# Second attention: exp tiles summed in six uneven groups with rescheduled DVE side work and PE sum matmuls, and the score-bound threshold raised to 60

A Trainium2 kernel in raw Bass, reviewed for correctness before it was run.

## The reference

~~~python
import numpy as np
import jax
import jax.numpy as jnp
def _softmax(x, axis=-1):
    return jax.nn.softmax(x, axis=axis)
def _gelu(x):
    return jax.nn.gelu(x, approximate=True)
def _silu(x):
    return jax.nn.silu(x)
def _sigmoid(x):
    return jax.nn.sigmoid(x)
def _layernorm(x, axis=-1, eps=1e-5):
    m = jnp.mean(x, axis=axis, keepdims=True)
    v = jnp.var(x, axis=axis, keepdims=True)
    return (x - m) / jnp.sqrt(v + eps)
def _scatter_add(tgt, idx, src, axis=0):
    return tgt.at[idx].add(src)
def _segment_sum(src, seg, n):
    return jax.ops.segment_sum(src, seg, n)
kernel_name = 'mk_conv_attn_hybrid_d2_conv_nhwc128_09f3d7'
def setup_inputs(seed: int = 0):
    np.random.seed(seed)
    _w = jnp.asarray
    def _rec_inputs():
        import jax
        import jax.numpy as jnp
        _gk = jax.random.key(seed)
        x = -0.0005207 + 1.001 * jax.random.normal(jax.random.fold_in(_gk, 1), (4, 64, 64, 128), jnp.float32)
        return x
    x = _rec_inputs()
    def _L0_conv_setup():
        import jax, jax.numpy as jnp
        import numpy as np
        NUM_HEAD = 8
        def conv_same(x, w, b):
            return jax.lax.conv_general_dilated(x, w, window_strides=(1, 1), padding='SAME', dimension_numbers=('NHWC', 'HWIO', 'NHWC')) + b
        def _gated_resnet(x, W1, b1, W2, b2, Wq, bq, Wk, bk, Wv, bv, W3, b3):
            B, H, W, C = x.shape
            c1 = conv_same(jax.nn.elu(x), W1, b1)
            c2 = conv_same(c1, W2, b2)
            a, b = jnp.split(c2, 2, axis=-1)
            c3 = a * jax.nn.sigmoid(b)
            N = H * W
            f = c3.reshape(B, N, C)
            q = f @ Wq + bq
            k = f @ Wk + bk
            v = f @ Wv + bv
            scale = jnp.float32(np.sqrt(C // 8))
            dot = jnp.einsum('bnd,bmd->bnm', q, k) / scale
            mask = jnp.tril(jnp.ones((N, N), jnp.float32), -1)
            dot = dot - (1.0 - mask) * 10000000000.0
            dot = dot - jnp.max(dot, axis=-1, keepdims=True)
            e = jnp.exp(dot) * mask
            probs = e / (jnp.sum(e, axis=-1, keepdims=True) + 1e-10)
            atten = jnp.einsum('bnm,bmd->bnd', probs, v)
            multihead = jnp.tile(atten, (1, 1, NUM_HEAD)).reshape(B, H, W, -1)
            mh = multihead @ W3 + b3
            c3 = c3 + mh.reshape(B, H, W, C)
            return x + c3
        key = jax.random.key(seed)
        ks = jax.random.split(key, 8)
        B, H, W, C = (4, 64, 64, 128)
        DQK, DV = (4, 16)
        s = 0.02
        return {'x': jax.random.normal(ks[0], (B, H, W, C), dtype=jnp.float32), 'W1': jax.random.normal(ks[1], (3, 3, C, C), dtype=jnp.float32) * s, 'b1': jnp.zeros((C,), jnp.float32), 'W2': jax.random.normal(ks[2], (3, 3, C, 2 * C), dtype=jnp.float32) * s, 'b2': jnp.zeros((2 * C,), jnp.float32), 'Wq': jax.random.normal(ks[3], (C, DQK), dtype=jnp.float32) * s, 'bq': jnp.zeros((DQK,), jnp.float32), 'Wk': jax.random.normal(ks[4], (C, DQK), dtype=jnp.float32) * s, 'bk': jnp.zeros((DQK,), jnp.float32), 'Wv': jax.random.normal(ks[5], (C, DV), dtype=jnp.float32) * s, 'bv': jnp.zeros((DV,), jnp.float32), 'W3': jax.random.normal(ks[6], (NUM_HEAD * DV, C), dtype=jnp.float32) * s, 'b3': jnp.zeros((C,), jnp.float32)}
    _L0_conv_all = _L0_conv_setup()
    _L0_conv_in = {k: v for k, v in _L0_conv_all.items() if k in ('W1', 'b1', 'W2', 'b2', 'Wq', 'bq', 'Wk', 'bk', 'Wv', 'bv', 'W3', 'b3', )}
    del _L0_conv_all
    def _L1_attn_setup():
        import jax, jax.numpy as jnp
        import numpy as np
        E = 128
        H = 4
        D = E // H
        key = jax.random.key(seed)
        ks = jax.random.split(key, 5)
        b, n = (4, 4096)
        x = jax.random.normal(ks[0], (b, n, E), dtype=jnp.float32)
        W_qkv = jax.random.normal(ks[1], (E, 3 * E), dtype=jnp.float32) * (1.0 / np.sqrt(E))
        b_qkv = jax.random.normal(ks[2], (3 * E,), dtype=jnp.float32) * 0.01
        W_proj = jax.random.normal(ks[3], (E, E), dtype=jnp.float32) * (1.0 / np.sqrt(E))
        b_proj = jax.random.normal(ks[4], (E,), dtype=jnp.float32) * 0.01
        return {'x': x, 'W_qkv': W_qkv, 'b_qkv': b_qkv, 'W_proj': W_proj, 'b_proj': b_proj}
    _L1_attn_all = _L1_attn_setup()
    _L1_attn_in = {k: v for k, v in _L1_attn_all.items() if k in ('W_qkv', 'b_qkv', 'W_proj', 'b_proj', )}
    del _L1_attn_all
    def _L1_ffn_setup():
        import jax, jax.numpy as jnp
        import numpy as np
        B, N, D, C, E, K = (8, 8192, 128, 128, 8, 2)
        key = jax.random.key(seed)
        k0, k1, k2 = jax.random.split(key, 3)
        x = jax.random.normal(k0, (B, N, D), dtype=jnp.float32)
        router_w = jax.random.normal(k1, (D, E), dtype=jnp.float32) * 0.05
        router_b = jnp.zeros((E,), dtype=jnp.float32)
        expert_w = jax.random.normal(k2, (E, D, C), dtype=jnp.float32) * (1.0 / np.sqrt(D))
        expert_b = jnp.zeros((E, C), dtype=jnp.float32)
        return {'x': x, 'router_w': router_w, 'router_b': router_b, 'expert_w': expert_w, 'expert_b': expert_b}
    _L1_ffn_all = _L1_ffn_setup()
    _L1_ffn_in = {k: v for k, v in _L1_ffn_all.items() if k in ('router_w', 'router_b', 'expert_w', 'expert_b', )}
    del _L1_ffn_all
    return {
        "x": x,
        "L0_conv_W1": _L0_conv_in["W1"],
        "L0_conv_b1": _L0_conv_in["b1"],
        "L0_conv_W2": _L0_conv_in["W2"],
        "L0_conv_b2": _L0_conv_in["b2"],
        "L0_conv_Wq": _L0_conv_in["Wq"],
        "L0_conv_bq": _L0_conv_in["bq"],
        "L0_conv_Wk": _L0_conv_in["Wk"],
        "L0_conv_bk": _L0_conv_in["bk"],
        "L0_conv_Wv": _L0_conv_in["Wv"],
        "L0_conv_bv": _L0_conv_in["bv"],
        "L0_conv_W3": _L0_conv_in["W3"],
        "L0_conv_b3": _L0_conv_in["b3"],
        "L1_attn_W_qkv": _L1_attn_in["W_qkv"],
        "L1_attn_b_qkv": _L1_attn_in["b_qkv"],
        "L1_attn_W_proj": _L1_attn_in["W_proj"],
        "L1_attn_b_proj": _L1_attn_in["b_proj"],
        "L1_ffn_router_w": _L1_ffn_in["router_w"],
        "L1_ffn_router_b": _L1_ffn_in["router_b"],
        "L1_ffn_expert_w": _L1_ffn_in["expert_w"],
        "L1_ffn_expert_b": _L1_ffn_in["expert_b"],
    }
def reference(x, L0_conv_W1, L0_conv_b1, L0_conv_W2, L0_conv_b2, L0_conv_Wq, L0_conv_bq, L0_conv_Wk, L0_conv_bk, L0_conv_Wv, L0_conv_bv, L0_conv_W3, L0_conv_b3, L1_attn_W_qkv, L1_attn_b_qkv, L1_attn_W_proj, L1_attn_b_proj, L1_ffn_router_w, L1_ffn_router_b, L1_ffn_expert_w, L1_ffn_expert_b):
    import jax
    import jax.numpy as jnp
    def _L0_conv_ref(x, W1, b1, W2, b2, Wq, bq, Wk, bk, Wv, bv, W3, b3):
        import jax, jax.numpy as jnp
        import numpy as np
        NUM_HEAD = 8
        def conv_same(x, w, b):
            return jax.lax.conv_general_dilated(x, w, window_strides=(1, 1), padding='SAME', dimension_numbers=('NHWC', 'HWIO', 'NHWC')) + b
        def _gated_resnet(x, W1, b1, W2, b2, Wq, bq, Wk, bk, Wv, bv, W3, b3):
            B, H, W, C = x.shape
            c1 = conv_same(jax.nn.elu(x), W1, b1)
            c2 = conv_same(c1, W2, b2)
            a, b = jnp.split(c2, 2, axis=-1)
            c3 = a * jax.nn.sigmoid(b)
            N = H * W
            f = c3.reshape(B, N, C)
            q = f @ Wq + bq
            k = f @ Wk + bk
            v = f @ Wv + bv
            scale = jnp.float32(np.sqrt(C // 8))
            dot = jnp.einsum('bnd,bmd->bnm', q, k) / scale
            mask = jnp.tril(jnp.ones((N, N), jnp.float32), -1)
            dot = dot - (1.0 - mask) * 10000000000.0
            dot = dot - jnp.max(dot, axis=-1, keepdims=True)
            e = jnp.exp(dot) * mask
            probs = e / (jnp.sum(e, axis=-1, keepdims=True) + 1e-10)
            atten = jnp.einsum('bnm,bmd->bnd', probs, v)
            multihead = jnp.tile(atten, (1, 1, NUM_HEAD)).reshape(B, H, W, -1)
            mh = multihead @ W3 + b3
            c3 = c3 + mh.reshape(B, H, W, C)
            return x + c3
        return _gated_resnet(x, W1, b1, W2, b2, Wq, bq, Wk, bk, Wv, bv, W3, b3)
    def _L1_attn_ref(x, W_qkv, b_qkv, W_proj, b_proj):
        import jax, jax.numpy as jnp
        import numpy as np
        E = 128
        H = 4
        D = E // H
        b, n, e = x.shape
        qkv = (x @ W_qkv + b_qkv).reshape(b, n, H, D, 3)
        qkv = jnp.transpose(qkv, (4, 0, 2, 1, 3))
        q, k, v = (qkv[0], qkv[1], qkv[2])
        scale = 1.0 / np.float32(np.sqrt(e))
        scores = jnp.einsum('bhnd,bhmd->bhnm', q, k) * scale
        att = jax.nn.softmax(scores, axis=-1)
        out = jnp.einsum('bhnm,bhmd->bhnd', att, v)
        out = jnp.transpose(out, (0, 2, 1, 3)).reshape(b, n, e)
        return out @ W_proj + b_proj
    def _L1_ffn_ref(x, router_w, router_b, expert_w, expert_b):
        import jax, jax.numpy as jnp
        import numpy as np
        B, N, D, C, E, K = (8, 8192, 128, 128, 8, 2)
        router_probs = jax.nn.softmax(x @ router_w + router_b, axis=-1)
        top_p, top_i = jax.lax.top_k(router_probs, K)
        top_p = top_p / jnp.sum(top_p, axis=-1, keepdims=True)
        expert_out = jnp.einsum('bnd,edc->bnec', x, expert_w) + expert_b
        gathered = jnp.take_along_axis(expert_out, top_i[..., None], axis=2)
        return jnp.einsum('bnk,bnkc->bnc', top_p, gathered)
    def _gn(v, G=32, eps=1e-5):
        B_, H_, W_, C_ = v.shape
        g = v.reshape(B_, H_, W_, G, C_ // G)
        m = jnp.mean(g, axis=(1, 2, 4), keepdims=True)
        s = jnp.var(g, axis=(1, 2, 4), keepdims=True)
        return ((g - m) / jnp.sqrt(s + eps)).reshape(v.shape)
    def _ln_c(v, eps=1e-6):
        m = jnp.mean(v, axis=-1, keepdims=True)
        s = jnp.var(v, axis=-1, keepdims=True)
        return (v - m) / jnp.sqrt(s + eps)
    def _ln_t(v, eps=1e-5):
        m = jnp.mean(v, axis=-1, keepdims=True)
        s = jnp.var(v, axis=-1, keepdims=True)
        return (v - m) / jnp.sqrt(s + eps)
    def _to_tokens(v):
        B_, H_, W_, C_ = v.shape
        return v.reshape(B_, H_ * W_, C_)
    def _from_tokens(t, like):
        return t.reshape(like.shape)
    x = _L0_conv_ref(x, L0_conv_W1, L0_conv_b1, L0_conv_W2, L0_conv_b2, L0_conv_Wq, L0_conv_bq, L0_conv_Wk, L0_conv_bk, L0_conv_Wv, L0_conv_bv, L0_conv_W3, L0_conv_b3)
    t = _to_tokens(x)
    t = t + _L1_attn_ref(_ln_t(t), L1_attn_W_qkv, L1_attn_b_qkv, L1_attn_W_proj, L1_attn_b_proj)
    t = t + _L1_ffn_ref(_ln_t(t), L1_ffn_router_w, L1_ffn_router_b, L1_ffn_expert_w, L1_ffn_expert_b)
    x = _from_tokens(t, x)
    return x
_drawn_inputs = setup_inputs
def setup_inputs(seed=0):
    import zlib
    import numpy as np
    out = dict(_drawn_inputs(seed))
    spreads = {'L0_conv_b1': (0.0, 0.1),
     'L0_conv_b2': (0.0, 0.1),
     'L0_conv_bq': (0.0, 2.0),
     'L0_conv_bk': (0.0, 2.0),
     'L0_conv_bv': (0.0, 0.1),
     'L0_conv_b3': (0.0, 0.1),
     'L1_ffn_router_b': (0.0, 0.1),
     'L1_ffn_expert_b': (0.0, 0.1)}
    factors = {'L0_conv_Wq': 64.0, 'L0_conv_Wk': 55.28}
    for name, (base, spread) in spreads.items():
        noise = np.random.default_rng([zlib.crc32(name.encode()), seed]).standard_normal(out[name].shape)
        drawn = base * np.exp(spread * noise) if base else spread * noise
        out[name] = jnp.asarray(drawn.astype(out[name].dtype))
    for name, factor in factors.items():
        out[name] = (out[name] * factor).astype(out[name].dtype)
    return out
~~~

## The kernel before

This version passed the check below.

Parts that the change does not touch are left out, as marked.

~~~python
from contextlib import ExitStack
import concourse.bass as bass
from concourse import mybir
ALU = mybir.AluOpType
ACT = mybir.ActivationFunctionType
F32 = mybir.dt.float32
F32R = mybir.dt.float32r
I32 = mybir.dt.int32
AX_X = mybir.AxisListType.X
P = 128
IMG = 64
PAD = IMG + 2
N = IMG * IMG
B = 4
T = N // P
CH = 512
J = N // CH
CT = CH // P
ROWS = CH // IMG
H, D = 4, 32
DQK, DV = 4, 16
E = 8
RING = 4
GROUP = 4
SAFE = -1.0
C_ID, C_TRI, C_TRI0, C_DEN, C_MASK, C_HEAD, C_DESC, C_COLS = 0, 128, 640, 768, 769, 771, 775, 783
def constants():
    import numpy as np
    c = np.zeros((P, C_COLS), np.float32)
    p = np.arange(P)
    c[:, C_ID:C_ID + P] = np.eye(P)
    tri = np.where(p[None, :] < p[:, None], 0.0, -4.0e10)
    c[:, C_TRI + CH - P:C_TRI + CH] = tri
    c[:, C_TRI0:C_TRI0 + P] = tri
    c[0, C_TRI0] = 0.0
    c[DV::32, C_DEN] = 1.0
    c[0:16, C_MASK] = [(r // DQK) % 2 for r in range(16)]
    c[0:16, C_MASK + 1] = [r // (2 * DQK) for r in range(16)]
    c[p, C_HEAD + p // D] = 1.0
    c[:, C_DESC:C_DESC + E] = np.arange(E, 0, -1)
    return c
PAIRS0 = sum(2 * (j + 1) for j in range(J))
TILES0 = sum(CT * (j + 1) for j in range(J))
QUADS0 = PAIRS0 // 2
STEPS = 71
LOOPS = J // 2 - 1
HALF = N // 2
SUMS1 = (GROUP - 1) * T // GROUP
GROUPS1 = T // GROUP
FIRST, LAST = 0, J - 1
Q_AT = J // 2 - 1
F_STEPS = J * (3 + CT * (E // 2))
ENGINES = 5
def conv_hybrid_kernel(nc, a, consts, out):
    with ExitStack() as ctx:
        def sb(name, shape, dt=F32):
            return ctx.enter_context(nc.sbuf_tensor(name, shape, dt))
        def sem(name):
            return ctx.enter_context(nc.semaphore(name))
        ps = ctx.enter_context(nc.psum_tensor("ps", [P, 8, CH], F32))
        con = sb("con", [P, C_COLS])
        b1 = sb("b1", [P, 1])
        b2 = sb("b2", [P, 2])
        b2h = sb("b2h", [P, 1])
        wq0 = sb("wq0", [P, 16])
        wk0 = sb("wk0", [P, 16])
        wv0 = sb("wv0", [P, DV])
        bqk0 = sb("bqk0", [16, 2])
        bqk0m = sb("bqk0m", [16, 2])
        bv0 = sb("bv0", [P, DV])
        w3 = sb("w3", [P, P + 1])
        b3 = sb("b3", [P, P])
        rden0 = sb("rden0", [P, CT])
        wqkv = sb("wqkv", [P, 3 * P])
        bqkv = sb("bqkv", [P, 3])
        bqkv_abs = sb("bqkv_abs", [P, 3])
        bqkv_row = sb("bqkv_row", [P, 3 * P])
        wproj = sb("wproj", [P, P])
        bproj = sb("bproj", [P, P])
        rw = sb("rw", [P, E])
# ... lines 81 to 84 left out
        xt = sb("xt", [P, T, P])
        prob = sb("prob", [P, RING, H, CH])
        psum4 = sb("psum4", [P, H, CH])
        w3all = psum4[:, 0:2, :].rearrange("p a b -> p (a b)").rearrange("p (h c) -> p h c", c=P)
        work = sb("work", [P, 4, CH])
        mv = sb("mv", [P, T, 2])
# ... lines 91 to 99 left out
        xhT = sb("xhT", [P, N])
        ring = prob[:, :, :, :].rearrange("p r h c -> p (r h c)")
        xin = ring[:, 0:N].rearrange("p (t c) -> p t c", c=P)
        gates = psum4[:, 1:3, :].rearrange("p a b -> p (a b)").rearrange("p (t w) -> p t w", w=32)
        scaled = ring[:, N:2 * N].rearrange("p (u e n) -> p u e n", u=2, e=E // 2)
        kparts = ring.rearrange("p (f s n) -> p f s n", f=2, s=2)
        early = ExitStack()
        def sbe(name, shape, dt=F32):
            return early.enter_context(nc.sbuf_tensor(name, shape, dt))
# ... lines 109 to 185 left out
        s_s1 = sem("scores1")
        s_e1 = sem("exp1_done")
        s_pv1 = sem("pv1_done")
        s_sum = sem("group_sums")
        s_dg = sem("group_sums_used")
        s_o1 = sem("attention_out")
        s_dc = sem("den1_inverted")
# ... lines 193 to 239 left out
        PREP = 3
        def ws(s):
            return wqkv[:, :].rearrange("p (c s) -> p s c", s=3)[:, s, :]
        def inner(padded, j, dy=1, dx=1):
            return padded[:, ROWS * j + dy:ROWS * j + dy + ROWS, dx:dx + IMG]
        def rows(ap):
            return ap.rearrange("p (r w) -> p r w", w=IMG)
        def kpart(j, part):
            at = CH * (j % (J // 2))
            return kparts[:, 2 * j // J, part, at:at + CH]
        def pair_of(j, i):
            return j * (j + 1) + i
        block = ctx.enter_context(nc.Block())
        @block.sync
        def _(sp):
# ... lines 255 to 268 left out
            def batch(b, last):
# ... lines 270 to 282 left out
                stack_queries(b, J - 1, 1)
                if not last:
                    sp.wait_ge(s_t1, b * J + J)
                    sp.sem_inc(s_none, 1)
# ... lines 287 to 300 left out
        def _(pool):
# ... lines 302 to 320 left out
            with pool.Fori(0, B) as b:
# ... lines 322 to 328 left out
                for j in range(J):
                    for i in range(CT):
                        n = pair_of(j, 2 * j + i // 2)
                        pool.wait_ge(s_e0, b * PAIRS0 + n + 1)
                        pool.sem_inc(s_none, 1)
                        tile = prob[:, n % RING, i % 2, 0:(i + 1) * P]
                        pool.affine_select(out=tile, in_=tile, pattern=[[1, (i + 1) * P]],
                                           compare_op=ALU.is_gt, fill=0.0, base=-P * i,
# ... lines 337 to 367 left out
        def _(act):
            act.wait_ge(s_prep, PREP)
            act.sem_inc(s_e1, 2)
            act.sem_inc(s_batch, 1)
            with act.Fori(0, B) as b:
# ... lines 373 to 410 left out
                for j in range(J):
                    for i in range(2 * (j + 1)):
                        n = pair_of(j, i)
                        act.wait_ge(s_s0, b * PAIRS0 + n + 1)
                        if n >= RING:
                            act.wait_ge(s_pv0, b * QUADS0 + (n - RING) // 2 + 1)
                        bank = 2 + 2 * (n % 2)
                        act.activation(prob[:, n % RING, 0:2, :], ps[:, bank:bank + 2, :], ACT.Exp,
                                       scale=0.25).then_inc(s_e0, 1)
                        if i == 1 and j:
                            keep_acc0(j - 1)
                keep_acc0(J - 1)
                def deviations(k):
                    act.wait_ge(s_var, b * 2 + k + 1)
                    act.activation(rstd[:, :], rstd[:, :], ACT.Sqrt).then_inc(s_sqrt, 1)
                def keep_normalised(k, j):
                    act.wait_ge(s_xhT, b * (2 * J) + k * J + j + 1)
                    act.activation(xhT[:, CH * j:CH * j + CH], ps[:, j % 2, :], ACT.Copy).then_inc(s_xhs, 1)
                def k_high(j):
                    act.wait_ge(s_absk, b * J + j + 1)
                    act.activation(kpart(j, 0).bitcast(F32R), ps[:, 3 + 4 * (j % 2), :], ACT.Identity,
                                   bias=bqkv[:, 1:2]).then_inc(s_khi, 1)
                def q_high(c, u):
                    act.wait_ge(s_qp, b * J + (c + 1))
                    act.sem_inc(s_none, 1)
                    act.activation(hi[:, u, :], ps[:, 4 + 2 * u, :], ACT.Identity, bias=bqkv[:, 0:1]).then_inc(s_qhi, 1)
                deviations(0)
                for j in range(J):
                    keep_normalised(0, j)
                    if j:
                        k_high(j - 1)
                        if j - 1 == Q_AT:
                            q_high(FIRST, 0)
                k_high(J - 1)
                def chunk(c, u):
                    C = b * J + c
                    for kt in range(T):
                        act.wait_ge(s_pv1, C * T + (kt + 1))
                        act.wait_ge(s_sum, C * SUMS1 + (3 * (kt // GROUP) + (1, 1, 2, 3)[kt % GROUP]))
                        if c is FIRST and kt in (0, 2):
                            act.wait_ge(s_kst[kt // 2], b * 192 + 192)
                        for h2 in range(2):
                            act.wait_ge(s_s1, C * (2 * T) + (2 * kt + h2 + 1))
                            act.activation(prob[:, kt % RING, 2 * h2:2 * h2 + 2, :], ps[:, 2 * h2:2 * h2 + 2, :],
                                           ACT.Exp, scale=float(P) ** -0.5).then_inc(s_e1, 1)
                        if kt == 22 and c is not LAST:
                            q_high(c + 1, 1 - u)
                chunk(FIRST, 0)
                with act.Fori(0, LOOPS) as i:
                    chunk(i * 2 + 1, 1)
                    chunk(i * 2 + 2, 0)
                chunk(LAST, 1)
                act.wait_ge(s_t1, b * J + J)
                deviations(1)
                for j in range(J):
                    keep_normalised(1, j)
                act.wait_ge(s_rexpi, b + 1)
                act.sem_inc(s_none, 1)
                act.activation(work[:, 0, 0:T * E], work[:, 0, 0:T * E], ACT.Exp).then_inc(s_rexp, 1)
                act.wait_ge(s_gT, b + 1)
                act.activation(work[:, 1, :], ps[:, 3, :], ACT.Copy)
                act.activation(psum4[:, 0, :], ps[:, 4, :], ACT.Copy).then_inc(s_gTs, 1)
                act.wait_ge(s_gTs, b + 1)
                for t in range(T):
                    j, at = t // CT, P * (t % CT)
                    act.wait_ge(s_y, b * T + t + 1)
                    if j >= 2 and t % CT == 0:
                        act.wait_ge(s_r, b * J + j - 1)
                    for e in range(E // 2):
                        last = act.activation(scaled[:, j % 2, e, at:at + P], ps[:, 2 * (t % 3) + 1, P * e:P * e + P],
                                              ACT.Identity, scale=gates[:, t, E // 2 + e:E // 2 + e + 1])
                    last.then_inc(s_ys, 1)
                act.wait_ge(s_ys, b * T + T)
                act.sem_inc(s_batch, 1)
        @block.vector
        def _(dve):
            steps = [0]
            def step(ins, base):
                steps[0] += 1
                ins.then_inc(s_v, 1)
                dve.wait_ge(s_v, base + steps[0])
            dve.memset(ones32[:, :], 1.0).then_inc(s_prep, 1)
            dve.wait_ge(s_w, 16 * len(weight_loads))
            dve.tensor_copy(w3[:, P:P + 1], con[:, C_DEN:C_DEN + 1])
            dve.tensor_reduce(w3[:, 0:P], w3all[:, :, :].rearrange("p h c -> p c h"), AX_X, ALU.add)
            dve.tensor_scalar(b2h[:, :], b2[:, 1:2], 0.5, None, ALU.mult)
            dve.scalar_tensor_tensor(bqkv_abs[:, :], bqkv[:, :], -1.0, bqkv[:, :], ALU.mult, ALU.max).then_inc(s_prep, 1)
            dve.tensor_tensor(bqk0m[:, :], bqk0[:, :], con[0:16, C_MASK:C_MASK + 2], ALU.mult).then_inc(s_prep, 1)
            dve.wait_ge(s_prep, PREP)
            dve.sem_inc(s_sum, 3)
            dve.sem_inc(s_batch, 1)
            with dve.Fori(0, B) as b:
                vb = b * STEPS
                dve.wait_ge(s_batch, b * ENGINES + ENGINES)
                dve.sem_inc(s_none, 1)
                def elu_min(j):
                    dve.wait_ge(s_xT, b * J + j + 1)
                    dve.tensor_scalar(work[:, j % 2, :], ps[:, j % 2, :], 0.0, None, ALU.min).then_inc(s_min, 1)
                dve.wait_ge(s_border, b * 7 + 1)
                elu_min(0)
                for j in range(J):
                    if j + 1 < J:
                        elu_min(j + 1)
                    dve.wait_ge(s_eexp, b * J + j + 1)
                    dve.scalar_tensor_tensor(inner(c0, j), rows(work[:, 2 + j % 2, :]), -1.0,
                                             rows(ps[:, j % 2, :]), ALU.add, ALU.max).then_inc(s_elu, 1)
                def gated(j):
                    dve.wait_ge(s_tanh, b * J + j + 1)
                    gate = work[:, j % 2, :]
                    step(dve.tensor_scalar(gate, gate, 0.5, 0.5, ALU.mult, ALU.add), vb)
                    dve.scalar_tensor_tensor(c3[:, j, :], ps[:, 4 + j % 2, :], b2[:, 0:1], gate,
                                             ALU.add, ALU.mult).then_inc(s_c3, 1)
                def split0(j):
                    dve.wait_ge(s_hm0, b * J + j + 1)
                    for s, dst in enumerate((q0, k0)):
                        last = dve.scalar_tensor_tensor(dst[0:16, j, :], ps[0:16, s, :], bqk0[:, s:s + 1],
# ... lines 527 to 539 left out
                def max_tiles(j):
                    for qt in range(CT):
                        for c in range(j + 1):
# ... lines 543 to 545 left out
                            if c < j:
                                ins = dve.tensor_reduce(mx[:, qt, c:c + 1], ps[:, m % 2, :], AX_X, ALU.max)
                            else:
                                dve.sem_inc(s_none, 1)
                                w = (qt + 1) * P
                                mask = con[:, C_TRI0:C_TRI0 + P] if j == qt == 0 else con[:, C_TRI + CH - w:C_TRI + CH]
                                ins = dve.tensor_tensor_reduce(out=ps[:, m % 2, 0:w], in0=ps[:, m % 2, 0:w], in1=mask,
                                                               scale=1.0, scalar=-3.0e38, op0=ALU.add, op1=ALU.max,
                                                               accum_out=mx[:, qt, c:c + 1])
                            ins.then_inc(s_mu, 1)
                    dve.wait_ge(s_mu, b * TILES0 + tile_no[0])
                    if j >= 2:
                        dve.wait_ge(s_mrow, b * J + j - 1)
                    dve.tensor_reduce(mneg[:, j % 2, :], mx[:, :, 0:j + 1], AX_X, ALU.max, negate=True)\
                       .then_inc(s_mneg, 1)
                    dve.wait_ge(s_mneg, b * J + j + 1)
# ... lines 562 to 615 left out
                def keys(j):
                    dve.wait_ge(s_qkv1, b * J + j + 1)
                    dve.tensor_reduce(absk[:, j:j + 1], ps[:, 3 + 4 * (j % 2), :], AX_X, ALU.max,
                                      apply_absolute_value=True).then_inc(s_absk, 1)
                    dve.tensor_reduce(absq[:, j:j + 1], ps[:, 2 + 4 * (j % 2), :], AX_X, ALU.max, apply_absolute_value=True)
                    dve.tensor_tensor(v1[:, CT * j:CT * j + CT, :],
                                      ps[:, 4 + j % 2, :].rearrange("p (t c) -> p t c", c=P),
# ... lines 623 to 634 left out
                for j in range(J):
# ... lines 636 to 638 left out
                    if j == Q_AT:
                        q_low(FIRST, 0)
                dve.wait_ge(s_klo, b * J + J)
                step(dve.tensor_reduce(bound[:, 0:1], absq[:, :], AX_X, ALU.max), vb)
                step(dve.tensor_reduce(bound[:, 1:2], absk[:, :], AX_X, ALU.max), vb)
                step(dve.tensor_tensor(bound[:, 0:2], bound[:, 0:2], bqkv_abs[:, 0:2], ALU.add), vb)
                dve.tensor_tensor(bound[:, 2:3], bound[:, 0:1], bound[:, 1:2], ALU.mult).then_inc(s_bnd, 1)
                dve.wait_ge(s_bm, b + 1)
                step(dve.tensor_reduce(flag[0:1, 0:1], ps[0:1, 6, 0:H], AX_X, ALU.max), vb)
                dve.tensor_scalar(flag[0:1, 1:2], flag[0:1, 0:1], SAFE * float(P) ** 0.5, None,
                                  ALU.is_lt).then_inc(s_flag, 1)
                dve.wait_ge(s_bp, b * 2 + 2)
                dve.wait_ge(s_flag, b + 1)
                dve.sem_inc(s_none, 1)
                small = dve.value_load(flag[0:1, 1:2].bitcast(I32), min_val=0, max_val=1 << 30)
                def invert1(c, u, k):
                    dve.wait_ge(s_dg, (b * J + c) * GROUPS1 + (GROUPS1 + 1))
                    dve.reciprocal(work[:, 0, P * k:P * k + P], ps[:, 5 + 2 * u, P * k:P * k + P]).then_inc(s_dc, 1)
                def divide1(c, u):
                    dve.wait_ge(s_pv1, (b * J + c) * T + (T + RING))
                    dve.wait_ge(s_dc, (b * J + c) * 4 + 4)
                    dve.tensor_tensor(work[:, 1, :], ps[:, 4 + 2 * u, :], work[:, 0, :], ALU.mult).then_inc(s_o1, 1)
                def residual1(c, u):
# ... lines 662 to 668 left out
                    for i in range(CT):
                        last = dve.bn_stats(st[:, i, :], t[:, i, :])
                    return last
                def chunk(c, u):
                    C = b * J + c
                    with dve.If(small > 0):
                        dve.sem_inc(s_shift, 1)
                        dve.sem_inc(s_gu, 2 * H * CT)
                        dve.sem_inc(s_gm, 1)
                    with dve.Else():
                        for h in range(H):
                            for qt in range(CT):
                                for half in range(2):
                                    m = 2 * (CT * h + qt) + half
                                    dve.wait_ge(s_gs, C * (2 * H * CT) + (m + 1))
                                    dve.tensor_reduce(mx[:, qt, 2 * h + half:2 * h + half + 1], ps[:, 0:4, :],
                                                      mybir.AxisListType.XY, ALU.max).then_inc(s_gu, 1)
                        dve.wait_ge(s_gu, C * (2 * H * CT) + 2 * H * CT)
                        for h in range(H):
                            last = dve.tensor_reduce(mneg[:, h, :], mx[:, :, 2 * h:2 * h + 2], AX_X, ALU.max,
                                                     negate=True)
                        last.then_inc(s_gm, 1)
                        for h in range(H):
                            dve.wait_ge(s_gr, C * H + (h + 1))
                            last = dve.tensor_copy(qst[96:97, u, h, :], ps[96:97, h, :])
                        last.then_inc(s_shift, 1)
                    for G in range(GROUPS1):
                        dve.wait_ge(s_e1, C * (2 * T) + (2 * (GROUP * G + 2) + 2))
                        dve.wait_ge(s_dg, C * GROUPS1 + (G + 1))
                        dve.tensor_tensor(psum4[:, :, :], prob[:, 0, :, :], prob[:, 1, :, :], ALU.add).then_inc(s_sum, 1)
                        if c is not FIRST:
                            if G < 4:
                                invert1(c - 1, 1 - u, G)
                            if G == 3:
                                divide1(c - 1, 1 - u)
                            elif G == 5:
                                residual1(c - 1, 1 - u)
                        for r in range(2, GROUP):
                            dve.wait_ge(s_e1, C * (2 * T) + (2 * (GROUP * G + r + 1) + 2))
                            dve.wait_ge(s_sum, C * SUMS1 + ((GROUP - 1) * G + 3 + r - 1))
                            dve.tensor_tensor(psum4[:, :, :], psum4[:, :, :], prob[:, r, :, :],
                                              ALU.add).then_inc(s_sum, 1)
                        if G == 5 and c is not LAST:
                            q_low(c + 1, 1 - u)
                chunk(FIRST, 0)
                with dve.Fori(0, LOOPS) as i:
                    chunk(i * 2 + 1, 1)
                    chunk(i * 2 + 2, 0)
                chunk(LAST, 1)
                for k in range(4):
                    invert1(LAST, 1, k)
                divide1(LAST, 1)
                step(residual1(LAST, 1), vb)
                dve.sem_inc(s_none, 1)
                for i in range(T):
                    last = dve.bn_aggr(mv[:, i, :], stats[:, i, :])
                step(last, vb)
                norm(1)
                for j in range(J):
                    normalise(1, j)
                dve.wait_ge(s_rl, b + 1)
                wide = [P, T, E]
                logit = work[:, 0, 0:T * E].rearrange("p (t e) -> p t e", e=E)
                pr = work[:, 1, 0:T * E].rearrange("p (t e) -> p t e", e=E)
                cand = work[:, 2, 0:T * E].rearrange("p (t e) -> p t e", e=E)
                sel = work[:, 3, 0:T * E].rearrange("p (t e) -> p t e", e=E)
                col = stats[:, :, 0:4]
                desc = con[:, C_DESC:C_DESC + E].unsqueeze(1).broadcast_to(wide)
                def over(c):
                    return col[:, :, c:c + 1].broadcast_to(wide)
                step(dve.tensor_tensor(logit, ps[:, 2, 0:T * E].rearrange("p (t e) -> p t e", e=E),
                                       rb[:, :].unsqueeze(1).broadcast_to(wide), ALU.add), vb)
                step(dve.tensor_reduce(col[:, :, 0], logit, AX_X, ALU.max), vb)
                dve.tensor_tensor(logit, logit, over(0), ALU.subtract).then_inc(s_rexpi, 1)
                dve.memset(psum4[:, 1:3, :], 0.0)
                dve.wait_ge(s_rexp, b + 1)
                step(dve.tensor_reduce(col[:, :, 0], logit, AX_X, ALU.add), vb)
                step(dve.reciprocal(col[:, :, 0], col[:, :, 0]), vb)
                step(dve.tensor_tensor(pr, logit, over(0), ALU.mult), vb)
                for r in range(2):
                    step(dve.tensor_reduce(col[:, :, 1 + r], pr, AX_X, ALU.max), vb)
                    step(dve.tensor_tensor(cand, pr, over(1 + r), ALU.is_equal), vb)
                    step(dve.tensor_tensor(cand, cand, desc, ALU.mult), vb)
                    step(dve.tensor_reduce(col[:, :, 3], cand, AX_X, ALU.max), vb)
                    step(dve.tensor_tensor(cand, cand, over(3), ALU.is_equal), vb)
                    if r == 0:
                        step(dve.tensor_tensor(sel, cand, pr, ALU.mult), vb)
                        step(dve.scalar_tensor_tensor(pr, cand, -2.0, pr, ALU.mult, ALU.add), vb)
                    else:
                        step(dve.tensor_tensor(cand, cand, pr, ALU.mult), vb)
                        step(dve.tensor_tensor(sel, sel, cand, ALU.add), vb)
# ... lines 760 to 768 left out
                def odd(j):
                    return psum4[:, 3, :] if j % 2 else work[:, 0, :]
                def finish(j):
                    res = work[:, 2 + j % 2, :]
# ... lines 773 to 776 left out
                for j in range(J):
# ... lines 778 to 784 left out
                    for i in range(CT):
# ... lines 786 to 788 left out
                        for e in range(E // 2):
                            y = ps[:, 2 * (t % 3), P * e:P * e + P]
                            ge = gates[:, t, e:e + 1]
                            if e == 1:
                                ins = dve.tensor_scalar(odd(j)[:, cols], y, ge, None, ALU.mult)
                            else:
                                r = odd(j)[:, cols] if e % 2 else res[:, cols]
                                ins = dve.scalar_tensor_tensor(r, y, ge, r, ALU.mult, ALU.add)
                            fstep(ins, 0 if e == E // 2 - 1 else 1)
                        dve.sem_inc(s_yu, 1)
                        if i == 1 and j:
                            finish(j - 1)
                finish(J - 1)
# ... lines 802 to 805 left out
        def _(pe):
            mm = nc.tensor.matmul
            pe.wait_ge(s_prep, PREP)
            pe.sem_inc(s_pv1, RING)
            pe.sem_inc(s_dg, 1)
            pe.sem_inc(s_batch, 1)
            with pe.Fori(0, B) as b:
# ... lines 813 to 868 left out
                def max_tile(j, m):
# ... lines 870 to 872 left out
                    if k >= 2:
                        pe.wait_ge(s_mu, b * TILES0 + k - 1)
                    w = CH if c < j else (qt + 1) * P
                    mm(ps[:, k % 2, 0:w], q0[0:16, j, P * qt:P * qt + P], k0[0:16, c, 0:w],
                       start=True, stop=True).then_inc(s_ms, 1)
# ... lines 878 to 895 left out
                def values0(j, d):
                    n = pair_of(j, 2 * d)
                    pe.wait_ge(s_e0, b * PAIRS0 + n + 2)
                    if d == j:
                        pe.wait_ge(s_mask0, b * (CT * J) + CT * j + CT)
                    if d == 0 and j:
                        pe.wait_ge(s_acc0, b * J + j)
                    for g in range(4):
                        last = mm(ps[32 * g:32 * g + 32, 6, :], v0[:, 4 * d + g, :],
                                  prob[:, (n + g // 2) % RING, g % 2, :], start=(d == 0), stop=(d == j))
                    last.then_inc(s_pv0, 1)
                def finish0(j):
# ... lines 908 to 931 left out
                for q, (j, d) in enumerate(quads):
                    tiles = CT * (j + 3) if j + 2 < J else 0
                    first, end = tiles * d // (j + 1), tiles * (d + 1) // (j + 1)
                    cut = [first, first + (end - first) // 3, first + 2 * (end - first) // 3] if d else [first] * 3
                    if q + 1 < len(quads):
                        nj, nd = quads[q + 1]
                        if nd == 0:
# ... lines 939 to 943 left out
                    values0(j, d)
                    if d == 0 and j:
                        finish0(j - 1)
                        if j + 1 < J:
# ... lines 948 to 950 left out
                    for m in range(cut[2], end):
                        max_tile(j + 2, m)
                    if d == j and j:
                        to_tokens0(j - 1)
                finish0(J - 1)
# ... lines 956 to 978 left out
                        last = mm(ps[:, 4 + j % 2, P * i:P * i + P], xh[:, P * i:P * i + P], ws(2), start=True, stop=True)
                    last.then_inc(s_qkv1, 1)
                    if j == Q_AT:
                        pe.wait_ge(s_v1, b * J + Q_AT)
                        mm(ps[:, 4, :], ws(0), xhT[:, 0:CH], start=True, stop=True).then_inc(s_qp, 1)
                pe.wait_ge(s_v1, b * J + J)
                pe.wait_ge(s_bnd, b + 1)
                pe.sem_inc(s_none, 1)
                mm(ps[0:1, 6, 0:H], bound[:, 2:3], con[:, C_HEAD:C_HEAD + H], start=True, stop=True).then_inc(s_bm, 1)
                pe.wait_ge(s_bp, b * 2 + 1)
                pe.wait_ge(s_flag, b + 1)
                pe.sem_inc(s_none, 1)
                small = pe.value_load(flag[0:1, 1:2].bitcast(I32), min_val=0, max_val=1 << 30)
                def scores1(C, u, kt, pair):
                    pe.wait_ge(s_e1, C * (2 * T) + (2 * kt + pair + 1))
                    for h in (2 * pair, 2 * pair + 1):
                        last = mm(ps[:, h, :], kst[0:97, h, P * kt:P * kt + P], qst[0:97, u, h, :],
                                  start=True, stop=True)
                    last.then_inc(s_s1, 1)
                def values1(C, u, kt):
                    pe.wait_ge(s_e1, C * (2 * T) + (2 * kt + 4))
                    for h in range(H):
                        last = mm(ps[D * h:D * h + D, 4 + 2 * u, :], v1[:, kt, D * h:D * h + D],
                                  prob[:, kt % RING, h, :], start=(kt == 0), stop=(kt == T - 1))
                    last.then_inc(s_pv1, 1)
                def sums1(C, u, G):
                    pe.wait_ge(s_sum, C * SUMS1 + ((GROUP - 1) * (G + 1) + 3))
                    for h in range(H):
                        last = mm(ps[D * h:D * h + D, 5 + 2 * u, :], ones32[:, :], psum4[:, h, :],
                                  start=(G == 0), stop=(G == GROUPS1 - 1))
                    last.then_inc(s_dg, 1)
                def project1(c, u):
                    pe.wait_ge(s_o1, b * J + (c + 1))
                    for k in range(CT):
                        last = mm(ps[:, 5 + 2 * u, P * k:P * k + P], work[:, 1, P * k:P * k + P], wproj[:, :],
                                  start=True, stop=True)
                    last.then_inc(s_pr, 1)
                def general_maxima(C, u):
                    for f in range(2):
                        pe.wait_ge(s_kst[f], b * 192 + 192)
                    for h in range(H):
                        for qt in range(CT):
                            for half in range(2):
                                m = 2 * (CT * h + qt) + half
                                if m == 0:
                                    pe.wait_ge(s_e1, C * (2 * T) + 2)
                                else:
                                    pe.wait_ge(s_gu, C * (2 * H * CT) + m)
                                for k in range(4):
                                    at = CH * (4 * half + k)
                                    last = mm(ps[:, k, :], qst[0:96, u, h, P * qt:P * qt + P],
                                              kst[0:96, h, at:at + CH], start=True, stop=True)
                                last.then_inc(s_gs, 1)
                    pe.wait_ge(s_gm, C + 1)
                    for h in range(H):
                        for qt in range(CT):
                            last = mm(ps[96:97, h, P * qt:P * qt + P], mneg[:, h, qt:qt + 1], ident,
                                      start=True, stop=True)
                        last.then_inc(s_gr, 1)
                def chunk(c, u):
                    C = b * J + c
                    at = b * (96 * J) + (c - u) * 96 + 192
                    pe.wait_ge(s_qst[u], at)
                    pe.sem_inc(s_none, 1)
                    with pe.If(small > 0):
                        pe.sem_inc(s_gs, 2 * H * CT)
                        pe.sem_inc(s_gr, H)
                    with pe.Else():
                        general_maxima(C, u)
                        pe.wait_ge(s_shift, C + 1)
                    for kt in range(T):
                        if c is FIRST and kt in (0, T // 2):
                            pe.wait_ge(s_kst[2 * kt // T], b * 192 + 192)
                        scores1(C, u, kt, 0)
                        if kt >= 2:
                            values1(C, u, kt - 2)
                        elif c is not FIRST:
                            values1(C - 1, 1 - u, T + kt - 2)
                        scores1(C, u, kt, 1)
                        if kt >= 6 and kt % GROUP == 2:
                            sums1(C, u, kt // GROUP - 1)
                        elif kt == 2 and c is not FIRST:
                            sums1(C - 1, 1 - u, GROUPS1 - 1)
                        if kt == 17 and c is not FIRST:
                            project1(c - 1, 1 - u)
                        if kt == 22 and c is not LAST:
                            if c is not FIRST:
                                pe.wait_ge(s_t1, C)
                            mm(ps[:, 4 + 2 * (1 - u), :], ws(0), xhT[:, bass.ds((c + 1) * CH, CH)],
                               start=True, stop=True).then_inc(s_qp, 1)
                chunk(FIRST, 0)
                with pe.Fori(0, LOOPS) as i:
                    chunk(i * 2 + 1, 1)
                    chunk(i * 2 + 2, 0)
                chunk(LAST, 1)
                for kt in (T - 2, T - 1):
                    values1(b * J + LAST, 1, kt)
                sums1(b * J + LAST, 1, GROUPS1 - 1)
                project1(LAST, 1)
                to_channels(1, 0)
                for j in range(J):
                    if j + 1 < J:
                        to_channels(1, j + 1)
                    pe.wait_ge(s_xhs, b * (2 * J) + J + j + 1)
                    for k in range(CT):
                        t = CT * j + k
                        last = mm(ps[:, 2, E * t:E * t + E], xhT[:, P * t:P * t + P], rw[:, :], start=True, stop=True)
                last.then_inc(s_rl, 1)
                pe.wait_ge(s_g, b + 1)
                gate = psum4[:, 1:3, :].rearrange("p a b -> p (a b)")
                for k in range(J):
                    last = nc.tensor.transpose(ps[:, 3 + k // 4, P * (k % 4):P * (k % 4) + P],
# ... lines 1091 to 1093 left out
                for j in range(J):
                    if j >= 2:
                        pe.wait_ge(s_ebu, b * J + j - 1)
                    gT = (work[:, 1, :] if j < 4 else psum4[:, 0, :])[:, P * (j % 4):P * (j % 4) + P]
                    for k in range(CT):
                        last = mm(ps[:, 6 + j % 2, P * k:P * k + P], gT, eb[:, k, :],
# ... lines 1100 to 1112 left out
_INS = ["x", "L0_conv_W1", "L0_conv_b1", "L0_conv_W2", "L0_conv_b2", "L0_conv_Wq", "L0_conv_bq", "L0_conv_Wk",
# ... lines 1114 to 1116 left out
def kernel(**inputs):
# ... lines 1118 to 1122 left out
    for name in _INS:
        arrays[f"in_{name}"] = np.ascontiguousarray(inputs[name])
        args[name] = nc.dram_tensor(f"in_{name}", arrays[f"in_{name}"].shape, F32, kind="ExternalInput").ap()
    arrays["in_constants"] = constants()
    consts = nc.dram_tensor("in_constants", (P, C_COLS), F32, kind="ExternalInput").ap()
    out = nc.dram_tensor("out_0", (B, IMG, IMG, P), F32, kind="ExternalOutput").ap()
    conv_hybrid_kernel(nc, args, consts, out)
    r = run_bass_kernel_spmd(nc, [arrays], core_ids=[0])
    return r.results[0]["out_0"]
~~~

## The change

The softmax denominators of the second attention are built by adding exp tiles on the Vector engine and feeding each group's sum to a ones matmul. The change replaces eight groups of four tiles with six groups cut at `GROUP_AT`, so TensorE does fewer sum matmuls. The previous chunk's inversion, division and residual move to chosen tiles. `SAFE = 60.0` lets a batch whose score bound is small skip the row-maximum pass and exponentiate without a shift.

~~~diff
--- before.py
+++ after.py
@@ -20,10 +20,10 @@
 H, D = 4, 32
 DQK, DV = 4, 16
 E = 8
 RING = 4
-GROUP = 4
-SAFE = -1.0
+GROUP_AT = [0, 6, 11, 16, 21, 26, T]
+SAFE = 60.0
 C_ID, C_TRI, C_TRI0, C_DEN, C_MASK, C_HEAD, C_DESC, C_COLS = 0, 128, 640, 768, 769, 771, 775, 783
 def constants():
     import numpy as np
     c = np.zeros((P, C_COLS), np.float32)
@@ -44,14 +44,23 @@
 QUADS0 = PAIRS0 // 2
 STEPS = 71
 LOOPS = J // 2 - 1
 HALF = N // 2
-SUMS1 = (GROUP - 1) * T // GROUP
-GROUPS1 = T // GROUP
+GROUPS1 = len(GROUP_AT) - 1
+SUMS1 = T - GROUPS1
 FIRST, LAST = 0, J - 1
+INVERT_AT, DIVIDE_AT, PROJECT_AT, RESIDUAL_AT = [4, 7, 9, 12], 14, 17, 19
+Q_AT_TILE, Q_LOW_AT = 22, 23
+SUM_LAG = 2
 Q_AT = J // 2 - 1
 F_STEPS = J * (3 + CT * (E // 2))
 ENGINES = 5
+def group_of(kt):
+    return max(g for g in range(GROUPS1) if GROUP_AT[g] <= kt)
+def sums_with(kt):
+    g = group_of(kt)
+    return GROUP_AT[g] - g + max(kt - GROUP_AT[g], 1)
+SUM_CREDIT = SUMS1 + 1 - sums_with(T - RING)
 def conv_hybrid_kernel(nc, a, consts, out):
     with ExitStack() as ctx:
         def sb(name, shape, dt=F32):
             return ctx.enter_context(nc.sbuf_tensor(name, shape, dt))
@@ -445,16 +454,17 @@
                 def chunk(c, u):
                     C = b * J + c
                     for kt in range(T):
                         act.wait_ge(s_pv1, C * T + (kt + 1))
-                        act.wait_ge(s_sum, C * SUMS1 + (3 * (kt // GROUP) + (1, 1, 2, 3)[kt % GROUP]))
+                        reader = sums_with(kt - RING) if kt >= RING else sums_with(kt - RING + T) - SUMS1
+                        act.wait_ge(s_sum, C * SUMS1 + (reader + SUM_CREDIT))
                         if c is FIRST and kt in (0, 2):
                             act.wait_ge(s_kst[kt // 2], b * 192 + 192)
                         for h2 in range(2):
                             act.wait_ge(s_s1, C * (2 * T) + (2 * kt + h2 + 1))
                             act.activation(prob[:, kt % RING, 2 * h2:2 * h2 + 2, :], ps[:, 2 * h2:2 * h2 + 2, :],
                                            ACT.Exp, scale=float(P) ** -0.5).then_inc(s_e1, 1)
-                        if kt == 22 and c is not LAST:
+                        if kt == Q_AT_TILE and c is not LAST:
                             q_high(c + 1, 1 - u)
                 chunk(FIRST, 0)
                 with act.Fori(0, LOOPS) as i:
                     chunk(i * 2 + 1, 1)
@@ -496,9 +506,9 @@
             dve.tensor_scalar(b2h[:, :], b2[:, 1:2], 0.5, None, ALU.mult)
             dve.scalar_tensor_tensor(bqkv_abs[:, :], bqkv[:, :], -1.0, bqkv[:, :], ALU.mult, ALU.max).then_inc(s_prep, 1)
             dve.tensor_tensor(bqk0m[:, :], bqk0[:, :], con[0:16, C_MASK:C_MASK + 2], ALU.mult).then_inc(s_prep, 1)
             dve.wait_ge(s_prep, PREP)
-            dve.sem_inc(s_sum, 3)
+            dve.sem_inc(s_sum, SUM_CREDIT)
             dve.sem_inc(s_batch, 1)
             with dve.Fori(0, B) as b:
                 vb = b * STEPS
                 dve.wait_ge(s_batch, b * ENGINES + ENGINES)
@@ -691,25 +701,30 @@
                         for h in range(H):
                             dve.wait_ge(s_gr, C * H + (h + 1))
                             last = dve.tensor_copy(qst[96:97, u, h, :], ps[96:97, h, :])
                         last.then_inc(s_shift, 1)
-                    for G in range(GROUPS1):
-                        dve.wait_ge(s_e1, C * (2 * T) + (2 * (GROUP * G + 2) + 2))
-                        dve.wait_ge(s_dg, C * GROUPS1 + (G + 1))
-                        dve.tensor_tensor(psum4[:, :, :], prob[:, 0, :, :], prob[:, 1, :, :], ALU.add).then_inc(s_sum, 1)
+                    for kt in range(1, T):
+                        G = group_of(kt)
+                        r = kt - GROUP_AT[G]
+                        if r == 0:
+                            continue
+                        dve.wait_ge(s_e1, C * (2 * T) + (2 * (kt + 1) + 2))
+                        if r == 1:
+                            dve.wait_ge(s_dg, C * GROUPS1 + (G + 1))
+                            dve.tensor_tensor(psum4[:, :, :], prob[:, (kt - 1) % RING, :, :], prob[:, kt % RING, :, :],
+                                              ALU.add).then_inc(s_sum, 1)
+                        else:
+                            dve.wait_ge(s_sum, C * SUMS1 + (sums_with(kt) - 1 + SUM_CREDIT))
+                            dve.tensor_tensor(psum4[:, :, :], psum4[:, :, :], prob[:, kt % RING, :, :],
+                                              ALU.add).then_inc(s_sum, 1)
                         if c is not FIRST:
-                            if G < 4:
-                                invert1(c - 1, 1 - u, G)
-                            if G == 3:
+                            if kt in INVERT_AT:
+                                invert1(c - 1, 1 - u, INVERT_AT.index(kt))
+                            elif kt == DIVIDE_AT:
                                 divide1(c - 1, 1 - u)
-                            elif G == 5:
+                            elif kt == RESIDUAL_AT:
                                 residual1(c - 1, 1 - u)
-                        for r in range(2, GROUP):
-                            dve.wait_ge(s_e1, C * (2 * T) + (2 * (GROUP * G + r + 1) + 2))
-                            dve.wait_ge(s_sum, C * SUMS1 + ((GROUP - 1) * G + 3 + r - 1))
-                            dve.tensor_tensor(psum4[:, :, :], psum4[:, :, :], prob[:, r, :, :],
-                                              ALU.add).then_inc(s_sum, 1)
-                        if G == 5 and c is not LAST:
+                        if kt == Q_LOW_AT and c is not LAST:
                             q_low(c + 1, 1 - u)
                 chunk(FIRST, 0)
                 with dve.Fori(0, LOOPS) as i:
                     chunk(i * 2 + 1, 1)
@@ -1001,9 +1016,9 @@
                         last = mm(ps[D * h:D * h + D, 4 + 2 * u, :], v1[:, kt, D * h:D * h + D],
                                   prob[:, kt % RING, h, :], start=(kt == 0), stop=(kt == T - 1))
                     last.then_inc(s_pv1, 1)
                 def sums1(C, u, G):
-                    pe.wait_ge(s_sum, C * SUMS1 + ((GROUP - 1) * (G + 1) + 3))
+                    pe.wait_ge(s_sum, C * SUMS1 + (GROUP_AT[G + 1] - (G + 1) + SUM_CREDIT))
                     for h in range(H):
                         last = mm(ps[D * h:D * h + D, 5 + 2 * u, :], ones32[:, :], psum4[:, h, :],
                                   start=(G == 0), stop=(G == GROUPS1 - 1))
                     last.then_inc(s_dg, 1)
@@ -1054,15 +1069,15 @@
                             values1(C, u, kt - 2)
                         elif c is not FIRST:
                             values1(C - 1, 1 - u, T + kt - 2)
                         scores1(C, u, kt, 1)
-                        if kt >= 6 and kt % GROUP == 2:
-                            sums1(C, u, kt // GROUP - 1)
-                        elif kt == 2 and c is not FIRST:
+                        if kt - SUM_LAG in GROUP_AT[1:]:
+                            sums1(C, u, GROUP_AT.index(kt - SUM_LAG) - 1)
+                        elif kt == SUM_LAG and c is not FIRST:
                             sums1(C - 1, 1 - u, GROUPS1 - 1)
-                        if kt == 17 and c is not FIRST:
+                        if kt == PROJECT_AT and c is not FIRST:
                             project1(c - 1, 1 - u)
-                        if kt == 22 and c is not LAST:
+                        if kt == Q_AT_TILE and c is not LAST:
                             if c is not FIRST:
                                 pe.wait_ge(s_t1, C)
                             mm(ps[:, 4 + 2 * (1 - u), :], ws(0), xhT[:, bass.ds((c + 1) * CH, CH)],
                                start=True, stop=True).then_inc(s_qp, 1)
~~~

## The check

The check is the build for the chip, then a run in the instruction-level simulator with its race detector on. The run must end, and the outputs must be finite and agree with the reference within bounds. The ways it can end:

A. it passes
B. a data race: two accesses to the same memory (SBUF, PSUM or DRAM) that nothing orders, a PSUM bank conflict among them
C. a semaphore race: a wait that different increments can meet, or an increment or clear that is not ordered with a wait and can change what the wait sees
D. deadlock or hang: instructions wait on each other for ever, whether the build finds the cycle, the simulator stops, or the run times out
E. NaN or inf turns up in an output or on the way
F. wrong values: finite, but they differ from the reference by more than the check allows
G. a read of memory that was never written or still holds another tile's data, or an access out of bounds
H. the build refuses the kernel: no space, an operand or instruction that the hardware rules do not allow, or a check of the builder such as low-precision accumulation
I. the chip stops the program with an error

## The review, before the run

**Totals.** `GROUP_AT = [0, 6, 11, 16, 21, 26, 32]` gives `GROUPS1` = 6 and group sizes 6, 5, 5, 5, 5, 6. The additions are 5+4+4+4+4+5 = 26, which equals `SUMS1 = T - GROUPS1`. `sums_with(28)` is 21+2 = 23, so `SUM_CREDIT` is 4. The DVE loop issues one `s_sum` increment for each `kt` outside `GROUP_AT`, again 26.

**`prob` ring (ACT writes, DVE and PE read).** ACT at tile `kt` must wait for the addition that consumed `kt - 4`.
- At `kt` 0..3 `reader` is -3, -2, -1, 0, so the waits are C*26 + 1..4. Chunk 0 meets them from the credit. Later chunks need 23..26 additions of the chunk before, which are tiles 28..31.
- At `kt` 4 and 5 both waits are C*26+5, the addition that reads tiles 0 and 1 together.
- At `kt` 10, `sums_with(6)` = 5+1 = 6, the first addition of group 1. The `max(..., 1)` handles each group's opening tile.
- The `s_pv1` wait on the PE reader is unchanged.
- The first addition reads `(kt - 1) % RING` and `kt % RING`, so a group may start at any slot.

**`psum4` (DVE writes, PE reads).** The opening addition waits `s_dg` at C*6+G+1, which with credit 1 means every earlier group's matmul is done. Later additions wait for the previous one through `sums_with(kt) - 1 + SUM_CREDIT`. `sums1` waits for `GROUP_AT[G + 1] - (G + 1)` additions plus the credit: 5, 9, 13, 17, 21, 26. All correct.

**PE placement.** `kt - SUM_LAG in GROUP_AT[1:]` holds at 8, 13, 18, 23 and 28, for G = 0..4. G = 5 runs at `kt` 2 of the next chunk, or after the last chunk. That is six `s_dg` increments per chunk, as `invert1` expects.

**Skipped side work.** `continue` skips `kt` 6, 11, 16, 21 and 26. The actions sit at 4, 7, 9, 12, 14, 19 and 23, so none is lost.

**Deadlock.**
- DVE at group start + 1 waits for a matmul that PE issues at start + 2. PE gets there needing exps only to start + 1, which need additions only to start - 3. This closes.
- `project1` at PE 17 waits for the division at DVE 14. DVE 12 needs `sums1` from PE 13.
- The residual at DVE 19 needs PE 17, and its group opening at DVE 17 needs PE 18.
- The query matmul at PE 22 waits on `s_t1` from DVE 19. `q_high` follows on ACT.
- DVE 22 needs `sums1` from PE 23, which needs exp 22, issued before `q_high`. `q_low` at DVE 23 then runs.

**PSUM banks.** Inversions finish reading bank 5+2u' before the division, and `project1` waits on `s_o1` before overwriting it. The query matmul overwrites bank 4+2u' after `s_t1`, later than the division's read. The next `sums1` into 5+2u' comes a chunk later. The PSUM page's rule about two open groups in one bank × quadrant is respected, because current and previous chunks use different banks, values and sums do too, and within a bank each head's output has its own quadrant.

**Fast branch.** The old threshold of -1 could never be met, so the previous version always ran the maxima. With roughly unit-normal q and k, the per-dimension maxima are near 3.7. The bound is then about 32*13.7 = 440 to 480, against 60*sqrt(128) = 679, so this branch runs. `1.0` read as an integer is 1065353216, below `1 << 30`. PE and DVE test the same flag after `s_flag` and advance the skipped semaphores by the amounts the other branch gives. Nothing waits on those increments here.

The lost waits are covered. PE still waits on `s_kst` at tiles 0 and 16, on `s_qst[u]`, and on `s_v1`, `s_bnd` and `s_flag` before reusing banks. ACT waits on both `s_kst` halves before overwriting the key staging in the ring. exp(60) times 4096 is about 5e29, finite in fp32.

**Least trusted place.** `scores1` reads `qst[0:97, u, h, :]`. The fast branch never writes row 96, so a zero fill must stand in the omitted lines. The structure was plainly designed for this branch, so the fill is likely. A leftover use of `GROUP` in omitted code is the other unseen risk.

Chances: A 88%, B 3%, C 1%, D 2%, E 1%, F 2%, G 2%, H 1%, I 0%.

Forecast: A

## The result

The version passed the check.

## Which parts matter

Each of these was run through the same check:

- the change without its part at lines 456 to 500 (from `if kt == 22 and c is not LAST:`) of the kernel before: deadlocked ("DeadlockException: Deadlock detected! / simulate(): machine quiescent with 26 timeline(s) still parked — deadlock: /   core 0 I-1443: parked on SemWait { wait: SyncWait { sync_type: semaphore, id: 170, ant_name: Some("group_sums"), wait_mode: sem_ge_reg, wait_value: None, wait_reg: Some("Activation_tmp_1439") }, receive_overhead_ns: 4 }")

## Why

**The credit on `s_sum`.** The one run with a part left out decides this place. Lines 456 to 500 of the kernel before hold two edits. The rename of 22 to `Q_AT_TILE` changes nothing, because the value is still 22. The other replaces `dve.sem_inc(s_sum, 3)` with `dve.sem_inc(s_sum, SUM_CREDIT)`, which adds 4: `SUMS1 + 1 - sums_with(T - RING)` is 26 + 1 - 23. The last group now starts at tile 26, so tile 28 is its third tile, read by addition 23.

The other formulas already assume 4. With a credit of 3, batch 0, chunk 0 goes as follows.

1. ACT tiles 0, 1 and 2 wait for 1, 2 and 3 and pass.
2. The first addition on DVE, at `kt` 1, raises `s_sum` to 4. ACT tile 3, waiting for 4, passes.
3. DVE at `kt` 2 waits for `sums_with(kt) - 1 + SUM_CREDIT` = 2 - 1 + 4 = 5. The count is 4, and in the printed code only DVE's own additions raise it after the start.
4. ACT tile 4 waits for `reader` 1 plus 4 = 5. With the credit one short, that count comes with the second addition, which DVE never issues. PE's first `sums1` needs 5 + 4 = 9.

The run ended in a deadlock, and the printed entry is Activation parked on `group_sums`, as the count predicts. The message does not name the tile.

**The `prob` ring.** ACT waits on the addition that read tile `kt - RING`, through `sums_with(kt - RING)`. For tiles 0 to 3 it uses tiles 28 to 31 of the previous chunk, additions 23 to 26. The term `max(kt - GROUP_AT[g], 1)` counts an opening tile with the second, since one addition reads both. A helper returning one less at opening tiles would let ACT overwrite an unread slot, a race (not run). The operands `(kt - 1) % RING` and `kt % RING` matter because group 1 opens at tile 6, slot 2. Keeping slots 0 and 1 would add the wrong tiles (not run).

**`psum4`.** The opening addition waits on `s_dg` at `C * GROUPS1 + (G + 1)`. With the initial credit of 1, that means all earlier sum matmuls have completed. PE then waits for 5, 9, 13, 17, 21 or 26 additions plus the credit before it reads. Both directions are ordered.

**Cross-engine order.** A group that starts at tile S opens on DVE at S + 1, and needs the sum matmul PE issues at S + 2. PE reaches that point with exps through S + 1. On `s_sum` those exps wait for the addition that read tile S - 3, which is earlier on DVE. So the wait goes forward and closes. `project1` at PE 17 needs the division at DVE 14, whose group opening at `kt` 12 needs the sum matmul at PE 13.

**The threshold.** `SAFE = 60.0` makes the unshifted branch reachable. The branch supplies `s_gs`, `s_gr`, `s_gu`, `s_gm` and `s_shift` in the amounts of the other branch. With the bound respected, an exponent stays below 60, and 4096 such terms stay finite in fp32.

**Not settled.** No run isolates `SAFE`, `GROUP_AT`, the side-work positions or `SUM_LAG`. Nothing shown says which branch the check's inputs took. Any fill of `qst` row 96 for the unshifted branch would be in lines left out.

## On a chip

The pass covers order and values in the simulator; nothing shown ran on a chip. The Trainium skill's page "ScalarE: Activation LUTs" says `exp` is a table fit, measured up to 165 ULP off, so the accuracy of the exp tiles there remains to be checked. No timing is shown, so any saving from six groups is also open.

## The review in hindsight

The forecast of A was right. The step that decided it was working the semaphore with numbers: "`SUM_CREDIT` is 4", then the ACT waits at tiles 0 to 3 and the pair of waits at tiles 4 and 5. The left-out run later deadlocked on exactly that quantity. The deadlock section also placed DVE's group opening against PE's sum matmul two tiles past the boundary and closed the loop.

There is one real flaw. "so this branch runs" states an estimate as a fact. The comparison of 440 to 480 with 679 assumes near-normal q and k, and no run shows the value of the flag. The review did not need the claim: it could have said that both branches advance the same counters and that the unshifted one rests on row 96 being filled.

Its account of the credit also stopped at the correct value. It did not say that the wait inside DVE's own chain, `sums_with(kt) - 1 + SUM_CREDIT`, blocks its own producer if the initial increment is one short, which is the sharpest consequence of that line.

## What to carry to other kernels

When a grouping of work changes, recompute the initial credit of every semaphore counted in that work, because it may depend, as `SUM_CREDIT` does, on where the last ring's worth of tiles falls among the groups. Then put the first few trips through with real numbers, including an engine's waits on its own increments: here a credit of 3 in place of 4 stopped the program. Derive the credit and all waits from one helper, so that they move together.
